# A change to a kernel

A Trainium2 kernel in Tile for eight cores. Each change is traced through the code before it is run; then its result is given, and at the end why.

## The inputs

From the reference program:

~~~python
kernel_name = 'mk_decoder_postln_d1_seqx_r4_f38077'
~~~

The reference program's inputs, by name, type and shape, before any split over the cores:

~~~text
x: bfloat16 [1, 2048, 256]
ctx_768: bfloat16 [1, 1601, 192]
L0_attn_Wr: bfloat16 [1024, 256]
L0_attn_br: bfloat16 [1024]
L0_attn_Wk: bfloat16 [1024, 256]
L0_attn_bk: bfloat16 [1024]
L0_attn_Wv: bfloat16 [1024, 256]
L0_attn_bv: bfloat16 [1024]
L0_attn_Wo: bfloat16 [256, 1024]
L0_attn_bo: bfloat16 [256]
L0_attn_time_decay: bfloat16 [1024]
L0_attn_U: bfloat16 [1024]
L0_xattn_ln1_g: bfloat16 [256]
L0_xattn_ln1_b: bfloat16 [256]
L0_xattn_ln2_g: bfloat16 [192]
L0_xattn_ln2_b: bfloat16 [192]
L0_xattn_Wq: bfloat16 [256, 256]
L0_xattn_bq: bfloat16 [256]
L0_xattn_Wk: bfloat16 [192, 256]
L0_xattn_bk: bfloat16 [256]
L0_xattn_Wv: bfloat16 [192, 256]
L0_xattn_bv: bfloat16 [256]
L0_xattn_Wo: bfloat16 [256, 256]
L0_xattn_bo: bfloat16 [256]
L0_ffn_w1: bfloat16 [1024, 256]
L0_ffn_conv_w: bfloat16 [1024, 1, 3]
L0_ffn_conv_b: bfloat16 [1024]
L0_ffn_w2: bfloat16 [256, 1024]
~~~

## The kernel

This version passes the check below. Parts that the changes do not touch are left out, as marked.

~~~python
import math
import concourse.tile as tile
from concourse import bass, mybir
from concourse.masks import make_identity
from concourse.replica_groups import get_cc_xor_peer_info
AF = mybir.ActivationFunctionType
ALU = mybir.AluOpType
AX = mybir.AxisListType
F32 = mybir.dt.float32
BF = mybir.dt.bfloat16
F16 = mybir.dt.float16
CORES = ("core_a", "core_b", "hbm")
EPS = 1e-5
_E = math.exp(-1.0 / 12.0)
EPS_R = _E / 2.0
EPS_K = _E + 0.3 * 1.0 / 11.0
EPS_V = _E
E_LO = math.exp(-20.0)
E_HI = math.exp(10.0)
RND = 1536.0
def input_shard_spec():
    return {
        "L0_ffn_w1": (CORES, None),
        "L0_ffn_conv_w": (CORES, None, None),
        "L0_ffn_w2": (None, CORES),
    }
def kernel(tc, ins, outs):
    nc = tc.nc
    G = [list(range(8))]
# ... lines 30 to 32 left out
    S = 1601
    ET = mybir.EngineType
    with tc.sbuf_pool(name="sb", bufs=1) as sb, tc.psum_pool(name="ps", bufs=8) as psp, tc.manual_schedule(
        engines={ET.PE, ET.DVE, ET.Activation, ET.SP, ET.Pool}
    ):
        def st(shape, dt, name):
            return sb.tile(shape, dt, name=name)
        def bank(shape, dt=F32):
            return psp.tile(shape, dt, name="b", tag="b")
# ... lines 42 to 51 left out
        ones = st([128, 512], BF, "ones")
# ... lines 53 to 61 left out
        wq = st([128, 2, 256], BF, "wq")
        wqT = st([128, 2, 256], BF, "wqT")
        wkxT = st([128, 2, 256], BF, "wkxT")
        wvxT = st([128, 2, 192], BF, "wvxT")
        wvx = st([128, 2, 256], BF, "wvx")
        wox = st([128, 2, 256], BF, "wox")
# ... lines 68 to 78 left out
        idb = st([128, 128], BF, "idb")
# ... lines 80 to 90 left out
        def crows(full, last):
            val = (pid_g < 6) * (pid_g * 256 + (full - last)) + last
            return nc.s_assert_within(val, 0, last, skip_runtime_bounds_check_because=why)
# ... lines 94 to 99 left out
        w2s = st([128, 2, 128], BF, "w2s")
# ... lines 101 to 114 left out
        brow = st([1, 1536], BF, "brow")
# ... lines 116 to 118 left out
        scratch = bank([128, 512])
        def spin(n, w=376):
            for _ in range(n):
                pe.matmul(scratch[:, 72 : 72 + w], lhsT=ones[:, 0:128], rhs=ones[:, 0:w], start=True, stop=True)
# ... lines 123 to 125 left out
        ones32 = st([128, 128], F32, "ones32")
# ... lines 127 to 134 left out
        bvo = st([128, 256], BF, "bvo")
# ... lines 136 to 175 left out
        def interp(o, e, lo, hi):
            v.scalar_tensor_tensor(o[:, :, lo:hi], xd[:, :, lo:hi], float(e), xT[:, :, bass.ds(xo + (2 + lo), hi - lo)], op0=ALU.mult, op1=ALU.add)
        v.tensor_tensor(xd[:], xT[:, :, bass.ds(xo, 256)], xT[:, :, bass.ds(xo + 2, 256)], op=ALU.subtract)
        interp(xk, EPS_K, 0, 128)
        v.tensor_scalar(rows[:], rows[:], k8[:, 6:7], None, op0=ALU.max)
        interp(xk, EPS_K, 128, 256)
        interp(xv, EPS_V, 0, 128)
        v.tensor_scalar(lw[:], ioi[:], k8[:, 3:4], k8[:, 4:5], op0=ALU.mult, op1=ALU.add)
        interp(xv, EPS_V, 128, 256)
        eu = st([128, 2, 1024], BF, "eu")
# ... lines 186 to 192 left out
        def k_mm(i):
            for b in range(2):
                zk[i, b] = bank([128, 512])
                for c in range(2):
                    pe.matmul(zk[i, b][:], lhsT=xk[:, c, tsl[i]], rhs=wkT[:, c, bsl[b]], start=(c == 0), stop=False)
            for b in range(2):
                r = slice(32 * b, 32 * b + 5)
                pe.matmul(zk[i, b][:], lhsT=lk[r, :], rhs=rows[r, bsl[b]], start=False, stop=True)
        def w_mm(i):
            for b in range(2):
                r = slice(32 * b, 32 * b + 5)
                pe.matmul(zk[i, b][:], lhsT=lw[r, tsl[i]], rhs=rows[r, bsl[b]], start=False, stop=True, skip_group_check=True)
        def v_mm(i):
            for b in range(2):
                zv[i, b] = bank([128, 512])
                for c in range(2):
                    pe.matmul(zv[i, b][:], lhsT=xv[:, c, tsl[i]], rhs=wvT[:, c, bsl[b]], start=(c == 0), stop=False)
            for b in range(2):
                r = slice(32 * b, 32 * b + 5)
                pe.matmul(zv[i, b][:], lhsT=lv[r, :], rhs=rows[r, bsl[b]], start=False, stop=True)
        def clip(t, i):
            v.tensor_scalar(t[:, i, :], t[:, i, :], E_HI, E_LO, op0=ALU.min, op1=ALU.max)
        cst = st([128, 2, 6], F32, "cst")
        cmv = st([128, 2, 2], F32, "cmv")
# ... lines 217 to 226 left out
        for i in range(2):
            v.bn_stats(cst[:, i, :], c_nat[:, i, :])
        for i in range(2):
            v.bn_aggr(cmv[:, i, :], cst[:, i, :])
        clip(eu, 0)
        v.tensor_scalar(cve[:], cmv[:, :, 1], EPS, None, op0=ALU.add)
        g.tensor_tensor(crs[:], cve[:], neghalf[:], op=ALU.pow)
        tri = st([128, 256], BF, "tri")
# ... lines 235 to 239 left out
        w_mm(1)
        a.copy(vv[:, 0, bsl[0]], zv[0, 0][:])
        v_mm(1)
        for i in range(2):
            for b in range(2):
                a.activation(ee[:, i, bsl[b]], zk[i, b][:], AF.Exp)
        a.copy(vv[:, 1, bsl[0]], zv[1, 0][:])
        interp(xr, EPS_R, 0, 256)
        clip(eu, 1)
        v.tensor_copy(vv[:, 0, bsl[1]], zv[0, 1][:])
        xc = st([128, 2, 256], BF, "xc")
        for i in range(2):
            v.tensor_scalar(xc[:, i, 0:192], c_nat[:, i, :], cmv[:, i, 0:1], crs[:, i : i + 1], op0=ALU.subtract, op1=ALU.mult)
        v.tensor_copy(xc[:, :, 192:256], xc[:, :, 128:192])
        v.tensor_reduce(tots[:, 16:17], w1s[:], axis=AX.X, op=ALU.add, apply_absolute_value=True)
        v.tensor_reduce(tots[:, 17:18], w2s[:].rearrange("p c h -> p (c h)"), axis=AX.X, op=ALU.add, apply_absolute_value=True)
        g.tensor_tensor(euv[:, 0, :], eu[:, 0, :], vv[:, 0, :], op=ALU.mult)
        clip(ee, 0)
# ... lines 258 to 263 left out
        def totals(q, src):
            for j in range(8):
                for i in range(2):
                    pe.matmul(
                        ptot[:, q * 8 + j : q * 8 + j + 1], lhsT=src[:, i, j * 128 : (j + 1) * 128], rhs=ones[:, 0:1],
                        start=(i == 0), stop=(i == 1),
                    )
        for j in range(0, 8, 2):
            if j == 6:
                totals(1, ee)
                totals(0, ev)
            z = bank([128, 2, 256])
            for h in range(2):
                js = slice((j + h) * 128, (j + h + 1) * 128)
                for c in range(2):
                    pe.matmul(z[:, h, :], lhsT=wrT[:, c, js], rhs=xr[:, c, :], start=(c == 0), stop=False)
                pe.matmul(z[:, h, :], lhsT=brr[:, js], rhs=ones[:, 0:256], start=False, stop=True)
            a.activation(sig[:, j : j + 2, :], z[:], AF.Tanh, scale=0.5)
        tot_all = st([128, 8, 18], F32, "tot_all")
        ctxT_all = st([128, 8, 512], BF, "ctxT_all")
        vp_all = st([128, 8, 514], BF, "vp_all")
        w1_all = st([128, 8, 768], BF, "w1_all")
        w2_all = st([128, 8, 256], BF, "w2_all")
        hl_all = st([128, 8, 4], BF, "hl_all")
        fin_all = [[st([128, 4, 256], BF, "fin_all%d%d" % (i, h)) for h in range(2)] for i in range(2)]
        v.tensor_copy(tots[:, 0:16], ptot)
        pct = bank([128, 2, 256], BF)
        for i in range(2):
            for c in range(2):
                pe.transpose(pct[:, c, i * 128 : (i + 1) * 128], xc[:, i, c * 128 : (c + 1) * 128], idb[:])
        a.preload_act_table_set("natural_log_exp_and_others")
        with tc.collective(
            replica_groups=G,
            shared_outs=[tot_all[:], ctxT_all[:], vp_all[:], w1_all[:], w2_all[:], hl_all[:]] + [f[:] for fs in fin_all for f in fs],
            sems=11,
        ) as cc:
            def allgather(dst, src, k):
                inc = cc.remote_dma_broadcast_einops(dst[:], src, remote_sem=cc.sems[k], repeat="R p f -> S p R f")
                cc.wait_inc(cc.sems[k], inc, acquire=[dst[:]])
            def peer(arm, rank):
                return get_cc_xor_peer_info(arm.logical - arm.logical % 8 + rank, rank, node_id_4=arm.node_id_4)
            sent = []
            def gather0(i, src, o):
                for arm in tc.SwitchCoreId([ET.Pool, ET.SP]):
# ... lines 308 to 314 left out
                    if rank == 0:
                        for h in range(2):
                            n = sum(bin(peer(arm, 4 * h + r).peer_dma_mask).count("1") for r in range(4))
                            cc.wait_inc(cc.sems[6 + 2 * i + h], n, acquire=[fin_all[i][h][:]])
                            sp.dma_start(out=o[:, 4 * h : 4 * h + 4, :], in_=fin_all[i][h][:])
                    sent.append(src)
                    n = bin(p.peer_dma_mask).count("1")
                    if i:
                        cc.wait_inc(done, 2 * n, acquire_for_writing=[sent[0], src], block_collective=True)
            allgather(tot_all, tots[:], 0)
            ab = []
            def ab_mm(j):
                js = slice(j * 128, (j + 1) * 128)
                t = bank([128, 2, 256])
                ab.append(t)
                for q, s1, s2 in ((1, ee, eu), (0, ev, euv)):
                    pe.matmul(t[:, q, :], lhsT=s1[:, 0, js], rhs=tri[:], start=True, stop=False)
                    pe.matmul(t[:, q, 128:256], lhsT=s1[:, 1, js], rhs=tri[:, 0:128], start=False, stop=False)
                    pe.matmul(t[:, q, 0:128], lhsT=s2[:, 0, js], rhs=idb[:], start=False, stop=False)
                    pe.matmul(t[:, q, 128:256], lhsT=s2[:, 1, js], rhs=idb[:], start=False, stop=True)
            cols = st([128, 12], F32, "cols")
            colb = st([128, 12], BF, "colb")
            ctxT = st([128, 2, 256], BF, "ctxT")
            tv = st([128, 4], BF, "tv")
            mw = st([128, 2, 256], BF, "mw")
            g2s = st([128, 2], F32, "g2s")
            us = st([128, 2], F32, "us")
            tmp = st([128, 16, 8], F32, "tmp")
            base = st([128, 16], F32, "base")
            wsum = st([128, 2], F32, "wsum")
            G1, B1, BQ, BV, G2, B2 = 0, 2, 4, 6, 8, 10
            v.tensor_tensor(euv[:, 1, :], eu[:, 1, :], vv[:, 1, :], op=ALU.mult)
            v.tensor_copy(ctxT[:], pct[:])
            allgather(ctxT_all, ctxT[:].rearrange("p c k -> p (c k)"), 1)
            ab_mm(0)
            ab_mm(1)
# ... lines 351 to 354 left out
            )
            v.tensor_reduce(base[:], tmp[:], axis=AX.X, op=ALU.add)
            v.tensor_reduce(wsum[:], tot_all[:, :, 16:18].rearrange("p r f -> p f r"), axis=AX.X, op=ALU.add)
            v.tensor_scalar(
                sig[:].rearrange("p j t -> p (j t)"), sig[:].rearrange("p j t -> p (j t)"), 0.5, 0.5, op0=ALU.mult, op1=ALU.add
            )
            lnB = st([128, 8, 256], F32, "lnB")
            rB = st([128, 8, 256], BF, "rB")
            rs = st([128, 8, 256], BF, "rs")
            P = st([128, 8, 256], BF, "P")
            def wo_mm(j):
                for i in range(2):
                    pe.matmul(
                        po[:, i, :], lhsT=P[:, j, tsl[i]], rhs=woT[:, j, :], start=False, stop=(j == 7), skip_group_check=True
                    )
            def ln_b(h):
                a.activation(lnB[:, h, :], ab[h][:, 1, :], AF.Ln, bias=base[:, 8 + h : 9 + h], scale=1.0)
            def exp_b(j):
                a.activation(rB[:, j : j + 2, :], lnB[:, j : j + 2, :], AF.Exp, scale=-1.0)
            def p_calc(j):
                v.tensor_tensor(rs[:, j : j + 2, :], rB[:, j : j + 2, :], sig[:, j : j + 2, :], op=ALU.mult)
                for h in (j, j + 1):
                    v.scalar_tensor_tensor(P[:, h, :], ab[h][:, 0, :], base[:, h : h + 1], rs[:, h, :], op0=ALU.add, op1=ALU.mult)
            pt = scratch[:, 452:456]
            pu = scratch[:, 456:458]
            pws = scratch[:, 450:452]
            wm = st([128, 2], F32, "wm")
            wi = st([128, 2], F32, "wi")
            pcb = scratch[:, 488:500].bitcast(BF)[:, 0:12]
            pe.transpose(pcb, vecB[:], idb[0:12, 0:12])
            po = bank([128, 2, 256])
            for i in range(2):
                pe.matmul(po[:, i, :], lhsT=ones[0:1, 0:128], rhs=brow[:, 0:256], start=(i == 0), stop=False, skip_group_check=True)
            for h in range(8):
                ln_b(h)
                if h > 0 and h % 2 == 0:
                    exp_b(h - 2)
                    p_calc(h - 2)
            exp_b(6)
            wo_mm(0)
            wo_mm(1)
            pwv = bank([128, 2, 192], BF)
            for e in range(2):
                es_ = slice(e * 128, (e + 1) * 128)
                for c in range(2):
                    pe.transpose(pwv[:, e, c * 128 : c * 128 + (128, 64)[c]], wvx[0 : (128, 64)[c], c, es_], idb[0 : (128, 64)[c], 0 : (128, 64)[c]])
            wo_mm(2)
            wo_mm(3)
            v.tensor_copy(cols[:], pcb)
            v.tensor_copy(colb[:], pcb)
            pwk = bank([128, 2, 192], BF)
            pwq = bank([128, 2, 256], BF)
            for e in range(2):
                es_ = slice(e * 128, (e + 1) * 128)
                for c in range(2):
                    pe.transpose(pwk[:, e, c * 96 : (c + 1) * 96], wkx[:, c, es_], idb[0:96, 0:96])
            wo_mm(4)
            wo_mm(5)
            for e in range(2):
                es_ = slice(e * 128, (e + 1) * 128)
                for c in range(2):
                    pe.transpose(pwq[:, e, c * 128 : (c + 1) * 128], wq[:, c, es_], idb[:])
            for e in range(2):
                for c in range(2):
                    pe.matmul(pt[:, e : e + 1], lhsT=wq[:, c, e * 128 : (e + 1) * 128], rhs=colb[:, B1 + c : B1 + c + 1], start=(c == 0), stop=(c == 1))
                pe.matmul(pt[:, 2 + e : 3 + e], lhsT=wvx[:, 0, e * 128 : (e + 1) * 128], rhs=colb[:, B2 : B2 + 1], start=True, stop=False)
                pe.matmul(pt[:, 2 + e : 3 + e], lhsT=wvx[0:64, 1, e * 128 : (e + 1) * 128], rhs=colb[0:64, B2 + 1 : B2 + 2], start=False, stop=True)
            pe.matmul(pws, lhsT=ones32[:], rhs=wsum[:], start=True, stop=True)
            a.copy(wvxT[:], pwv[:])
            a.copy(wkxT[:, :, 0:192], pwk[:])
            a.copy(wkxT[:, :, 192:256], pwk[:, :, 128:192])
            a.copy(wqT[:], pwq[:])
            p_calc(6)
            v.tensor_tensor(tv[:], pt, cols[:, BQ : BQ + 4], op=ALU.add)
            v.tensor_scalar(wm[:], pws, 1.0 / 262144.0, 1e-5, op0=ALU.mult, op1=ALU.max)
            v.reciprocal(wi[:], wm[:])
            v.tensor_scalar(g2s[:], cols[:, G2 : G2 + 2], 1.0 / 16.0, None, op0=ALU.mult)
            wo_mm(6)
            wo_mm(7)
            for c in range(2):
                for e in range(2):
                    pe.matmul(pu[:, c : c + 1], lhsT=wkxT[:, e, c * 128 : (c + 1) * 128], rhs=tv[:, e : e + 1], start=(e == 0), stop=(e == 1))
            pm = bank([128, 2, 256])
            for c in range(2):
                for e in range(2):
                    pe.matmul(pm[:, c, :], lhsT=wqT[:, e, c * 128 : (c + 1) * 128], rhs=wkxT[:, e, :], start=(e == 0), stop=(e == 1))
            pw = bank([128, 2, 256])
            for e in range(2):
                pe.matmul(pw[:, 0, :], lhsT=wvxT[:, e, 0:128], rhs=wox[:, e, :], start=(e == 0), stop=(e == 1))
            for e in range(2):
                pe.matmul(pw[0:64, 1, :], lhsT=wvxT[:, e, 128:192], rhs=wox[:, e, :], start=(e == 0), stop=(e == 1))
            pbv = bank([1, 256])
            for e in range(2):
                pe.matmul(pbv[:], lhsT=tv[:, 2 + e : 3 + e], rhs=wox[:, e, :], start=(e == 0), stop=False)
            pe.matmul(pbv[:], lhsT=ones[0:1, 0:1], rhs=brow[:, 256:512], start=False, stop=True)
            for c in range(2):
                a.activation(mw[:, c, :], pm[:, c, :], AF.Identity, scale=cols[:, G1 + c : G1 + c + 1])
            a.activation(wvo[:, 0, :], pw[:, 0, :], AF.Identity, scale=cols[:, G2 : G2 + 1])
            a.activation(wvo[0:64, 1, :], pw[0:64, 1, :], AF.Identity, scale=cols[0:64, G2 + 1 : G2 + 2])
            a.copy(bvo[0:1, :], pbv[:])
            def vp_mm(i):
                pe.matmul(pvp[:, i, :], lhsT=ctxT[:, 0, tsl[i]], rhs=wvo[:, 0, :], start=True, stop=False)
                pe.matmul(pvp[:, i, :], lhsT=ctxT[:, 1, tsl[i]], rhs=wvo[:, 1, :], start=False, stop=False)
                pe.matmul(pvp[:, i, :], lhsT=ones[:, 0:128], rhs=bvo[:], start=False, stop=True)
            def stats(r, name):
                s6 = st([128, 6], F32, name + "s6")
                mv = st([128, 2], F32, name + "mv")
                v.bn_stats(s6[:], r)
                v.bn_aggr(mv[:], s6[:])
                return mv
            wir = st([1, 128], BF, "wir")
            x1 = st([128, 2, 256], F32, "x1")
            x1hT = [st([128, 2, 128], BF, "x1hT%d" % i) for i in range(2)]
            r1 = [st([128, 256], F32, "r1_%d" % i) for i in range(2)]
            mv1, rst1x, rst1 = [], [], []
            x1h = [st([128, 256], BF, "x1h_%d" % i) for i in range(2)]
            qT = [[st([128, 128], BF, "qT%d%d" % (i, c)) for c in range(2)] for i in range(2)]
            q1 = st([128, 256], F16, "q1")
            cwf = st([128, 3], F32, "cwf")
            q1t = st([128, 3, 256], BF, "q1t")
            vv2 = [st([128, 2], F32, "vv2_%d" % i) for i in range(2)]
            for i in range(2):
                rst1x.append(st([128, 1], F32, "rst1x%d" % i))
                rst1.append(st([128, 1], F32, "rst1%d" % i))
                v.tensor_tensor(r1[i][:], po[:, i, :], x_nat[:, i, :], op=ALU.add)
                mv1.append(stats(r1[i][:], "l1_%d" % i))
                v.tensor_scalar(vv2[i][:, 1:2], mv1[i][:, 1:2], 1.0 + EPS, EPS * EPS, op0=ALU.mult, op1=ALU.add)
                g.tensor_tensor(rst1x[i][:], vv2[i][:, 1:2], neghalf[:, 0:1], op=ALU.pow)
            v.tensor_tensor(us[:], pu, g2s[:], op=ALU.mult)
            v.tensor_scalar(q1[:], w1s[:], wi[:, 0:1], RND, op0=ALU.mult, op1=ALU.add)
            v.tensor_scalar(x1h[0][:], r1[0][:], mv1[0][:, 0:1], rst1x[0][:], op0=ALU.subtract, op1=ALU.mult)
            v.tensor_scalar(q1[:], q1[:], RND - 1.0, RND + 1.0, op0=ALU.max, op1=ALU.min)
            v.tensor_copy(cwf[:], cws[:])
            v.tensor_scalar(wir[:], ones[0:1, 0:128], wi[0:1, 0:1], None, op0=ALU.mult)
            v.tensor_scalar(x1h[1][:], r1[1][:], mv1[1][:, 0:1], rst1x[1][:], op0=ALU.subtract, op1=ALU.mult)
            px1, pq = {}, {}
            def x1_t(i):
                px1[i] = bank([128, 2, 128], BF)
                for c in range(2):
                    pe.transpose(px1[i][:, c, :], x1h[i][:, c * 128 : (c + 1) * 128], idb[:])
                a.copy(x1hT[i][:], px1[i][:])
            def q_mm(i):
                for c2 in range(2):
                    pq[i, c2] = bank([128, 128])
                    for c in range(2):
                        pe.matmul(pq[i, c2][:], lhsT=mw[:, c, c2 * 128 : (c2 + 1) * 128], rhs=x1hT[i][:, c, :], start=(c == 0), stop=(c == 1))
                v.tensor_scalar(qT[i][0][:], pq[i, 0][:], g2s[:, 0:1], us[:, 0:1], op0=ALU.mult, op1=ALU.add)
                a.activation(qT[i][1][:], pq[i, 1][:], AF.Identity, scale=g2s[:, 1:2], bias=us[:, 1:2])
            spin(4)
            x1_t(0)
            pvp = bank([128, 2, 256])
            vp_mm(0)
            q_mm(0)
            vp_mm(1)
            x1_t(1)
            q_mm(1)
            a.copy(vp[:, :, 0:256], pvp[:])
            allgather(vp_all, vp[:].rearrange("p i n -> p (i n)"), 2)
            for k in range(3):
                v.tensor_scalar(q1t[:, k, :], q1[:], RND, cwf[:, k : k + 1], op0=ALU.subtract, op1=ALU.mult)
            pq1 = bank([128, 6, 128], BF)
            for k in range(3):
                for c in range(2):
                    pe.transpose(pq1[:, k * 2 + c, :], q1t[:, k, c * 128 : (c + 1) * 128], idb[:])
            w1t = st([128, 768], BF, "w1t")
            a.copy(w1t[:], pq1[:].rearrange("p k h -> p (k h)"))
            allgather(w1_all, w1t[:], 3)
            for i in range(2):
                v.tensor_scalar(vv2[i][:, 0:1], mv1[i][:, 1:2], EPS, None, op0=ALU.add)
                g.tensor_tensor(rst1[i][:], vv2[i][:, 0:1], neghalf[:, 0:1], op=ALU.pow)
            for i in range(2):
                g.tensor_scalar(x1[:, i, :], r1[i][:], mv1[i][:, 0:1], rst1[i][:], op0=ALU.subtract, op1=ALU.mult)
            q2 = st([128, 2, 128], F16, "q2")
            q2b = st([128, 2, 128], BF, "q2b")
            g.tensor_scalar(q2[:], w2s[:], wi[:, 1:2], RND, op0=ALU.mult, op1=ALU.add)
            g.tensor_scalar(q2[:], q2[:], RND - 1.0, RND + 1.0, op0=ALU.max, op1=ALU.min)
            g.tensor_scalar(q2b[:], q2[:], RND, None, op0=ALU.subtract)
            NCH = [512, 512, 512, S - 1536]
            NK = 13
            pT = st([128, NK, 256], BF, "pT")
            es = [st([128, 1664], BF, "es%d" % i) for i in range(2)]
            mx4 = [st([128, 4], F32, "mx4_%d" % i) for i in range(2)]
            nm = [st([128, 1], F32, "nm_%d" % i) for i in range(2)]
            tail = bank([128, 512])
            scs = [[None] * 4, [None] * 4]
            def score(i):
                def c0(n):
                    w = NCH[n]
                    if n < 3:
                        scs[i][n] = bank([128, 512])[:]
                        pe.matmul(
                            scs[i][n].rearrange("p (s k) -> p s k", s=2), lhsT=qT[i][0][:],
                            rhs=ctxT_all[:, 2 * n : 2 * n + 2, 0:256], start=True, stop=False,
                        )
                    else:
                        scs[i][n] = (tail if i == 0 else scratch)[:, 0:w]
                        pe.matmul(scs[i][n], lhsT=qT[i][0][:], rhs=ctxT_all[:, 6, 0:w], start=True, stop=False)
                def c1(n):
                    w = NCH[n]
                    h = slice(64 * (n % 2), 64 * (n % 2) + 64)
                    if n < 3:
                        pe.matmul(
                            scs[i][n].rearrange("p (s k) -> p s k", s=2), lhsT=qT[i][1][h, :],
                            rhs=ctxT_all[h, 2 * n : 2 * n + 2, 256:512], start=False, stop=True,
                        )
                    else:
                        pe.matmul(scs[i][n], lhsT=qT[i][1][h, :], rhs=ctxT_all[h, 6, 256 : 256 + w], start=False, stop=True)
                if i == 0:
                    order = ((c0, 0), (c1, 0), (c0, 1), (c1, 1), (c0, 2), (c0, 3), (c1, 2), (c1, 3))
                else:
                    order = ((c0, 3), (c1, 3), (c0, 0), (c0, 1), (c1, 0), (c1, 1), (c0, 2), (c1, 2))
                for f, n in order:
                    f(n)
            def smax(i):
                for n in ((0, 1, 2, 3), (3, 0, 1, 2))[i]:
                    v.reduce_max(mx4[i][:, n : n + 1], scs[i][n], axis=AX.X)
                v.tensor_reduce(nm[i][:], mx4[i][:], axis=AX.X, op=ALU.max, negate=True)
            def sexp(i):
                for n in range(4):
                    a.activation(es[i][:, n * 512 : n * 512 + NCH[n]], scs[i][n], AF.Exp, bias=nm[i][:], scale=1.0)
            score(0)
            smax(0)
            sexp(0)
            score(1)
            smax(1)
            pa = [None, None]
            pps = {}
            def trans(i, k4):
                ks = range(4 * k4, min(4 * k4 + 4, NK))
                pp = pps[i, k4] = bank([128, 4, 128], BF)
                for k in ks:
                    w = 128 if k < 12 else S - 1536
                    pe.transpose(pp[0:w, k - 4 * k4, :], es[i][:, k * 128 : k * 128 + w], idb[:])
            def pcopy(i, k4, f=v.tensor_copy):
                if k4 < 3:
                    f(pT[:, 4 * k4 : 4 * k4 + 4, tsl[i]], pps[i, k4][:])
                else:
                    f(pT[0 : S - 1536, 12, tsl[i]], pps[i, k4][0 : S - 1536, 0, :])
            def av(i, k4):
                if k4 == 0:
                    pa[i] = bank([128, 512])
                for k in range(4 * k4, min(4 * k4 + 4, NK)):
                    w = 128 if k < 12 else S - 1536
                    pe.matmul(
                        pa[i][:, 0:257], lhsT=pT[0:w, k, tsl[i]], rhs=vp_all[0:w, k // 2, (k % 2) * 257 : (k % 2) * 257 + 257],
                        start=(k == 0), stop=(k == NK - 1),
                    )
            xdq = [st([128, 256], BF, "xdq%d" % i) for i in range(2)]
            dd = [st([128, 256], F32, "dd%d" % i) for i in range(2)]
            rst2 = [st([128, 1], F32, "rst2_%d" % i) for i in range(2)]
            mxa = [st([128, 1], F32, "mxa%d" % i) for i in range(2)]
            def ln2a(i):
                rsum = st([128, 1], F32, "rsum%d" % i)
                r2 = st([128, 256], F32, "r2_%d" % i)
                s6 = st([128, 6], F32, "l2s6%d" % i)
                mv = st([128, 2], F32, "l2mv%d" % i)
                ve = st([128, 1], F32, "ve2_%d" % i)
                v.reciprocal(rsum[:], pa[i][:, 256:257])
                yield
                v.scalar_tensor_tensor(r2[:], pa[i][:, 0:256], rsum[:], x1[:, i, :], op0=ALU.mult, op1=ALU.add)
                yield
                v.bn_stats(s6[:], r2[:])
                yield
                v.bn_aggr(mv[:], s6[:])
                yield
                v.tensor_scalar(ve[:], mv[:, 1:2], EPS, None, op0=ALU.add)
                g.tensor_tensor(rst2[i][:], ve[:], neghalf[:, 0:1], op=ALU.pow)
                v.tensor_scalar(dd[i][:], r2[:], mv[:, 0:1], None, op0=ALU.subtract)
                yield
                v.tensor_reduce(mxa[i][:], dd[i][:], axis=AX.X, op=ALU.max, apply_absolute_value=True)
                yield
            def ln2b(i):
# ... lines 627 to 629 left out
                sr = st([128, 1], F32, "sr%d" % i)
                xq = st([128, 256], F16, "xq%d" % i)
                v.tensor_scalar(m5[:], mxa[i][:], rst2[i][:], 1e-5, op0=ALU.mult, op1=ALU.max)
                yield
                v.reciprocal(sc_[:], m5[:])
                v.tensor_scalar(dq[:], m5[:], 1.0 / 127.0, None, op0=ALU.mult)
                yield
                v.tensor_scalar(sr[:], sc_[:], 127.0, rst2[i][:], op0=ALU.mult, op1=ALU.mult)
                yield
                v.tensor_scalar(xq[:], dd[i][:], sr[:], RND, op0=ALU.mult, op1=ALU.add)
                yield
                v.tensor_scalar(xdq[i][:], xq[:], RND, dq[:], op0=ALU.subtract, op1=ALU.mult)
                yield
            def run(*gens):
                gens = list(gens)
                while gens:
                    for t in list(gens):
                        if next(t, StopIteration) is StopIteration:
                            gens.remove(t)
            for k4 in range(4):
                trans(0, k4)
            pcopy(0, 0, a.copy)
            sexp(1)
            a.preload_act_table_set("silu_and_others")
# ... lines 654 to 664 left out
            trans(1, 2)
            pcopy(1, 2, a.copy)
            trans(1, 3)
            pcopy(1, 3, a.copy)
            av(1, 1)
            run(ln2a(0))
            av(1, 2)
            av(1, 3)
            pq2 = bank([128, 2, 128], BF)
            for c in range(2):
                pe.transpose(pq2[:, c, :], q2b[:, c, :], idb[:])
            w2t = st([128, 256], BF, "w2t")
            a.copy(w2t[:], pq2[:].rearrange("p c h -> p (c h)"))
            allgather(w2_all, w2t[:], 4)
            w1v = w1_all[:].rearrange("p r (k h) -> p r k h", k=6)
            hb = [[bank([128, 512]) for _ in range(2)] for _ in range(2)]
            x2 = st([128, 2, 256], F32, "x2")
            x2T = st([128, 2, 258], BF, "x2T")
            hls = st([128, 4], BF, "hls")
            phl = scratch[:, 460:464]
            def tap(i, k, last, bs=(0, 1)):
                for b in bs:
                    for c in range(2):
                        pe.matmul(
                            hb[i][b][:].rearrange("p (r h) -> p r h", r=4), lhsT=x2T[:, c, i * 128 + k : i * 128 + k + 128],
                            rhs=w1v[:, 4 * b : 4 * b + 4, k * 2 + c, :], start=False, stop=(last and c == 1),
                        )
            for i in range(2):
                for b in range(2):
                    pe.matmul(hb[i][b][:], lhsT=wir[:], rhs=brow[:, 512 + 512 * b : 1024 + 512 * b], start=True, stop=False)
            def x2t(i):
                px = bank([128, 2, 128], BF)
                for c in range(2):
                    pe.transpose(px[:, c, :], xdq[i][:, c * 128 : (c + 1) * 128], idb[:])
                for c in range(2):
                    pe.matmul(phl[:, 2 * c + i : 2 * c + i + 1], lhsT=xdq[i][:, c * 128 : (c + 1) * 128], rhs=idb[:, 127 * i : 127 * i + 1], start=True, stop=True)
                a.copy(x2T[:, :, 1 + i * 128 : 129 + i * 128], px[:])
            spin(9)
            run(ln2a(1), ln2b(0))
            x2t(0)
            run(ln2b(1))
            tap(0, 1, False)
            x2t(1)
            v.tensor_copy(hls[:], phl)
            allgather(hl_all, hls[:], 5)
            for i in range(2):
                g.tensor_scalar(x2[:, i, :], dd[i][:], rst2[i][:], None, op0=ALU.mult)
            v.tensor_copy(hp[:, 1:9, :], hl_all[:])
            v.tensor_copy(x2T[:, :, 0:1], hp[:, bass.ds(pid_v, 1), :].rearrange("p s (c k) -> p (s c) k", c=2)[:, :, 1:2])
            v.tensor_copy(x2T[:, :, 257:258], hp[:, bass.ds(pid_v + 2, 1), :].rearrange("p s (c k) -> p (s c) k", c=2)[:, :, 0:1])
            tap(0, 2, False)
            tap(1, 1, False)
            tap(0, 0, True)
            for b in range(2):
                tap(1, 0, False, (b,))
                tap(1, 2, True, (b,))
            hs = [st([128, 1024], BF, "hs%d" % i) for i in range(2)]
            hq = [st([128, 1024], F16, "hq%d" % i) for i in range(2)]
            hqT = [st([128, 8, 128], BF, "hqT%d" % i) for i in range(2)]
            dqm = [st([128, 1], F32, "dqm%d" % i) for i in range(2)]
# ... lines 725 to 728 left out
            def silu(i):
                for b in range(2):
                    a.activation(hs[i][:, bsl[b]], hb[i][b][:], AF.Silu, scale=wm[:, 0:1])
            def hmax(i, b):
                v.tensor_reduce(mh[i][:, b : b + 1], hs[i][:, bsl[b]], axis=AX.X, op=ALU.max, apply_absolute_value=True)
            def hscale(i):
                v.tensor_scalar(mh1[i][:], mh[i][:, 0:1], mh[i][:, 1:2], 1e-5, op0=ALU.max, op1=ALU.max)
                v.tensor_scalar(dqh[i][:], mh1[i][:], 1.0 / 127.0, None, op0=ALU.mult)
                v.reciprocal(sch[i][:], dqh[i][:])
            def hquant(i, b, f=v):
                if f is v:
                    v.tensor_scalar(hq[i][:, bsl[b]], hs[i][:, bsl[b]], sch[i][:], RND, op0=ALU.mult, op1=ALU.add)
                else:
                    a.activation(hq[i][:, bsl[b]], hs[i][:, bsl[b]], AF.Copy, scale=sch[i][:], bias=RND)
            ph, pf = {}, {}
            def ht(i):
                for b in range(2):
                    ph[i, b] = bank([128, 4, 128], F16)
                    for r in range(4):
                        pe.transpose(ph[i, b][:, r, :], hq[i][:, (4 * b + r) * 128 : (4 * b + r + 1) * 128], idh[:])
            def w2_mm(i, rs=range(8)):
                if 0 in rs:
                    pf[i] = bank([128, 256])
                for r in rs:
                    pe.matmul(pf[i][:], lhsT=hqT[i][:, r, :], rhs=w2_all[:, r, :], start=(r == 0), stop=(r == 7))
            o = outs[0][0].rearrange("(r a p) c -> a p r c", p=128, a=2)
            def ln3(i):
                r3 = st([128, 256], F32, "r3_%d" % i)
                v.scalar_tensor_tensor(r3[:], pf[i][:], dqm[i][:], x2[:, i, :], op0=ALU.mult, op1=ALU.add)
                yield
                s6 = st([128, 6], F32, "l3s6%d" % i)
                mv = st([128, 2], F32, "l3mv%d" % i)
                v.bn_stats(s6[:], r3[:])
                yield
                v.bn_aggr(mv[:], s6[:])
                yield
                ve = st([128, 1], F32, "ve3_%d" % i)
                rst = st([128, 1], F32, "rst3_%d" % i)
                v.tensor_scalar(ve[:], mv[:, 1:2], EPS, None, op0=ALU.add)
                g.tensor_tensor(rst[:], ve[:], neghalf[:, 0:1], op=ALU.pow)
                yield
                fo = st([128, 256], BF, "fo%d" % i)
                v.tensor_scalar(fo[:], r3[:], mv[:, 0:1], rst[:], op0=ALU.subtract, op1=ALU.mult)
                gather0(i, fo[:], o[i])
                yield
# ... lines 774 to 778 left out
            for b in range(2):
                hquant(0, b)
            v.tensor_tensor(dqm[0][:], dqh[0][:], wm[:, 1:2], op=ALU.mult)
            hmax(1, 0)
            hmax(1, 1)
            hscale(1)
            for b in range(2):
                hquant(1, b)
            v.tensor_tensor(dqm[1][:], dqh[1][:], wm[:, 1:2], op=ALU.mult)
            ht(0)
            for b in range(2):
                a.activation(hqT[0][:, 4 * b : 4 * b + 4, :], ph[0, b][:], AF.Copy, bias=-RND)
            w2_mm(0)
            t = [ln3(0), ln3(1)]
            next(t[0])
            ht(1)
            a.activation(hqT[1][:, 0:4, :], ph[1, 0][:], AF.Copy, bias=-RND)
            v.tensor_scalar(hqT[1][:, 4:8, :], ph[1, 1][:], RND, None, op0=ALU.subtract)
            w2_mm(1)
            for k in (0, 0, 0, 1, 0, 1, 1, 1, 1):
                next(t[k])
~~~

## The check

Each version is built for the chip and then run in the instruction-level simulator with its race detector on. The run must end, and the outputs must be finite and agree with the reference within bounds. A version can fail by a data race, a semaphore race, a deadlock, NaN or inf, wrong values, a read of memory that it has not written, or a refusal by the build. The simulator fills memory that was never written with NaN and refuses most reads of bytes that still belong to an earlier tile. Tile gives a tile its slot at its first write; tiles of one tag take their slots in the order in which the code first writes them, while other ready work may be reordered; a deadlock over slots is found when the kernel is built. The race detector takes semaphore waits and drains, with what follows from them, as order. Queue order serves between TensorE's matmuls and transposes, except in the row-tile case below; on another engine it does not order a compute instruction's write after an earlier compute instruction's read, whatever the distance. It also counts as data races, when nothing orders them, two engines on one PSUM bank and 32-partition quadrant, reads included; two matmuls from different row tiles of one tiling mode into one bank and quadrant; and two Pool instructions in which different Q7 cores both read or both write the same 16 partitions, the cores being counted from each operand's start partition. A wait on an engine's compute instruction covers its earlier compute instructions. Most reads of SBUF or PSUM bytes last written under another tensor's name are refused, padding included.

## Change 1, to the kernel above

~~~diff
--- before.py
+++ after.py
@@ -414,35 +414,31 @@
                 es_ = slice(e * 128, (e + 1) * 128)
                 for c in range(2):
                     pe.transpose(pwq[:, e, c * 128 : (c + 1) * 128], wq[:, c, es_], idb[:])
-            for e in range(2):
-                for c in range(2):
-                    pe.matmul(pt[:, e : e + 1], lhsT=wq[:, c, e * 128 : (e + 1) * 128], rhs=colb[:, B1 + c : B1 + c + 1], start=(c == 0), stop=(c == 1))
-                pe.matmul(pt[:, 2 + e : 3 + e], lhsT=wvx[:, 0, e * 128 : (e + 1) * 128], rhs=colb[:, B2 : B2 + 1], start=True, stop=False)
-                pe.matmul(pt[:, 2 + e : 3 + e], lhsT=wvx[0:64, 1, e * 128 : (e + 1) * 128], rhs=colb[0:64, B2 + 1 : B2 + 2], start=False, stop=True)
-            pe.matmul(pws, lhsT=ones32[:], rhs=wsum[:], start=True, stop=True)
             a.copy(wvxT[:], pwv[:])
             a.copy(wkxT[:, :, 0:192], pwk[:])
             a.copy(wkxT[:, :, 192:256], pwk[:, :, 128:192])
             a.copy(wqT[:], pwq[:])
             p_calc(6)
-            v.tensor_tensor(tv[:], pt, cols[:, BQ : BQ + 4], op=ALU.add)
-            v.tensor_scalar(wm[:], pws, 1.0 / 262144.0, 1e-5, op0=ALU.mult, op1=ALU.max)
-            v.reciprocal(wi[:], wm[:])
-            v.tensor_scalar(g2s[:], cols[:, G2 : G2 + 2], 1.0 / 16.0, None, op0=ALU.mult)
             wo_mm(6)
             wo_mm(7)
-            for c in range(2):
-                for e in range(2):
-                    pe.matmul(pu[:, c : c + 1], lhsT=wkxT[:, e, c * 128 : (c + 1) * 128], rhs=tv[:, e : e + 1], start=(e == 0), stop=(e == 1))
             pm = bank([128, 2, 256])
             for c in range(2):
                 for e in range(2):
                     pe.matmul(pm[:, c, :], lhsT=wqT[:, e, c * 128 : (c + 1) * 128], rhs=wkxT[:, e, :], start=(e == 0), stop=(e == 1))
+            for e in range(2):
+                for c in range(2):
+                    pe.matmul(pt[:, e : e + 1], lhsT=wq[:, c, e * 128 : (e + 1) * 128], rhs=colb[:, B1 + c : B1 + c + 1], start=(c == 0), stop=(c == 1))
+                pe.matmul(pt[:, 2 + e : 3 + e], lhsT=wvx[:, 0, e * 128 : (e + 1) * 128], rhs=colb[:, B2 : B2 + 1], start=True, stop=False)
+                pe.matmul(pt[:, 2 + e : 3 + e], lhsT=wvx[0:64, 1, e * 128 : (e + 1) * 128], rhs=colb[0:64, B2 + 1 : B2 + 2], start=False, stop=True)
+            pe.matmul(pws, lhsT=ones32[:], rhs=wsum[:], start=True, stop=True)
             pw = bank([128, 2, 256])
             for e in range(2):
                 pe.matmul(pw[:, 0, :], lhsT=wvxT[:, e, 0:128], rhs=wox[:, e, :], start=(e == 0), stop=(e == 1))
             for e in range(2):
                 pe.matmul(pw[0:64, 1, :], lhsT=wvxT[:, e, 128:192], rhs=wox[:, e, :], start=(e == 0), stop=(e == 1))
+            for c in range(2):
+                for e in range(2):
+                    pe.matmul(pu[:, c : c + 1], lhsT=wkxT[:, e, c * 128 : (c + 1) * 128], rhs=tv[:, e : e + 1], start=(e == 0), stop=(e == 1))
             pbv = bank([1, 256])
             for e in range(2):
                 pe.matmul(pbv[:], lhsT=tv[:, 2 + e : 3 + e], rhs=wox[:, e, :], start=(e == 0), stop=False)
@@ -456,37 +452,45 @@
                 pe.matmul(pvp[:, i, :], lhsT=ctxT[:, 0, tsl[i]], rhs=wvo[:, 0, :], start=True, stop=False)
                 pe.matmul(pvp[:, i, :], lhsT=ctxT[:, 1, tsl[i]], rhs=wvo[:, 1, :], start=False, stop=False)
                 pe.matmul(pvp[:, i, :], lhsT=ones[:, 0:128], rhs=bvo[:], start=False, stop=True)
-            def stats(r, name):
-                s6 = st([128, 6], F32, name + "s6")
-                mv = st([128, 2], F32, name + "mv")
-                v.bn_stats(s6[:], r)
-                v.bn_aggr(mv[:], s6[:])
-                return mv
             wir = st([1, 128], BF, "wir")
             x1 = st([128, 2, 256], F32, "x1")
             x1hT = [st([128, 2, 128], BF, "x1hT%d" % i) for i in range(2)]
             r1 = [st([128, 256], F32, "r1_%d" % i) for i in range(2)]
-            mv1, rst1x, rst1 = [], [], []
             x1h = [st([128, 256], BF, "x1h_%d" % i) for i in range(2)]
             qT = [[st([128, 128], BF, "qT%d%d" % (i, c)) for c in range(2)] for i in range(2)]
             q1 = st([128, 256], F16, "q1")
             cwf = st([128, 3], F32, "cwf")
             q1t = st([128, 3, 256], BF, "q1t")
             vv2 = [st([128, 2], F32, "vv2_%d" % i) for i in range(2)]
-            for i in range(2):
-                rst1x.append(st([128, 1], F32, "rst1x%d" % i))
-                rst1.append(st([128, 1], F32, "rst1%d" % i))
+            l6 = [st([128, 6], F32, "l1s6%d" % i) for i in range(2)]
+            mv1 = [st([128, 2], F32, "l1mv%d" % i) for i in range(2)]
+            rst1x = [st([128, 1], F32, "rst1x%d" % i) for i in range(2)]
+            rst1 = [st([128, 1], F32, "rst1%d" % i) for i in range(2)]
+            def r1_sum(i):
                 v.tensor_tensor(r1[i][:], po[:, i, :], x_nat[:, i, :], op=ALU.add)
-                mv1.append(stats(r1[i][:], "l1_%d" % i))
+            def r1_var(i):
+                v.bn_aggr(mv1[i][:], l6[i][:])
                 v.tensor_scalar(vv2[i][:, 1:2], mv1[i][:, 1:2], 1.0 + EPS, EPS * EPS, op0=ALU.mult, op1=ALU.add)
                 g.tensor_tensor(rst1x[i][:], vv2[i][:, 1:2], neghalf[:, 0:1], op=ALU.pow)
+            def x1_hat(i):
+                v.tensor_scalar(x1h[i][:], r1[i][:], mv1[i][:, 0:1], rst1x[i][:], op0=ALU.subtract, op1=ALU.mult)
+            r1_sum(0)
+            v.bn_stats(l6[0][:], r1[0][:])
+            r1_sum(1)
+            r1_var(0)
+            v.bn_stats(l6[1][:], r1[1][:])
+            v.tensor_tensor(tv[:], pt, cols[:, BQ : BQ + 4], op=ALU.add)
+            v.tensor_scalar(wm[:], pws, 1.0 / 262144.0, 1e-5, op0=ALU.mult, op1=ALU.max)
+            r1_var(1)
+            x1_hat(0)
+            v.tensor_scalar(g2s[:], cols[:, G2 : G2 + 2], 1.0 / 16.0, None, op0=ALU.mult)
+            v.reciprocal(wi[:], wm[:])
             v.tensor_tensor(us[:], pu, g2s[:], op=ALU.mult)
             v.tensor_scalar(q1[:], w1s[:], wi[:, 0:1], RND, op0=ALU.mult, op1=ALU.add)
-            v.tensor_scalar(x1h[0][:], r1[0][:], mv1[0][:, 0:1], rst1x[0][:], op0=ALU.subtract, op1=ALU.mult)
+            x1_hat(1)
             v.tensor_scalar(q1[:], q1[:], RND - 1.0, RND + 1.0, op0=ALU.max, op1=ALU.min)
             v.tensor_copy(cwf[:], cws[:])
             v.tensor_scalar(wir[:], ones[0:1, 0:128], wi[0:1, 0:1], None, op0=ALU.mult)
-            v.tensor_scalar(x1h[1][:], r1[1][:], mv1[1][:, 0:1], rst1x[1][:], op0=ALU.subtract, op1=ALU.mult)
             px1, pq = {}, {}
             def x1_t(i):
                 px1[i] = bank([128, 2, 128], BF)
@@ -500,35 +504,23 @@
                         pe.matmul(pq[i, c2][:], lhsT=mw[:, c, c2 * 128 : (c2 + 1) * 128], rhs=x1hT[i][:, c, :], start=(c == 0), stop=(c == 1))
                 v.tensor_scalar(qT[i][0][:], pq[i, 0][:], g2s[:, 0:1], us[:, 0:1], op0=ALU.mult, op1=ALU.add)
                 a.activation(qT[i][1][:], pq[i, 1][:], AF.Identity, scale=g2s[:, 1:2], bias=us[:, 1:2])
-            spin(4)
+            spin(1)
             x1_t(0)
             pvp = bank([128, 2, 256])
             vp_mm(0)
             q_mm(0)
+            x1_t(1)
             vp_mm(1)
-            x1_t(1)
             q_mm(1)
             a.copy(vp[:, :, 0:256], pvp[:])
             allgather(vp_all, vp[:].rearrange("p i n -> p (i n)"), 2)
             for k in range(3):
                 v.tensor_scalar(q1t[:, k, :], q1[:], RND, cwf[:, k : k + 1], op0=ALU.subtract, op1=ALU.mult)
-            pq1 = bank([128, 6, 128], BF)
-            for k in range(3):
-                for c in range(2):
-                    pe.transpose(pq1[:, k * 2 + c, :], q1t[:, k, c * 128 : (c + 1) * 128], idb[:])
-            w1t = st([128, 768], BF, "w1t")
-            a.copy(w1t[:], pq1[:].rearrange("p k h -> p (k h)"))
-            allgather(w1_all, w1t[:], 3)
             for i in range(2):
                 v.tensor_scalar(vv2[i][:, 0:1], mv1[i][:, 1:2], EPS, None, op0=ALU.add)
                 g.tensor_tensor(rst1[i][:], vv2[i][:, 0:1], neghalf[:, 0:1], op=ALU.pow)
             for i in range(2):
                 g.tensor_scalar(x1[:, i, :], r1[i][:], mv1[i][:, 0:1], rst1[i][:], op0=ALU.subtract, op1=ALU.mult)
-            q2 = st([128, 2, 128], F16, "q2")
-            q2b = st([128, 2, 128], BF, "q2b")
-            g.tensor_scalar(q2[:], w2s[:], wi[:, 1:2], RND, op0=ALU.mult, op1=ALU.add)
-            g.tensor_scalar(q2[:], q2[:], RND - 1.0, RND + 1.0, op0=ALU.max, op1=ALU.min)
-            g.tensor_scalar(q2b[:], q2[:], RND, None, op0=ALU.subtract)
             NCH = [512, 512, 512, S - 1536]
             NK = 13
             pT = st([128, NK, 256], BF, "pT")
@@ -573,6 +565,18 @@
                 for n in range(4):
                     a.activation(es[i][:, n * 512 : n * 512 + NCH[n]], scs[i][n], AF.Exp, bias=nm[i][:], scale=1.0)
             score(0)
+            pq1 = bank([128, 6, 128], BF)
+            for k in range(3):
+                for c in range(2):
+                    pe.transpose(pq1[:, k * 2 + c, :], q1t[:, k, c * 128 : (c + 1) * 128], idb[:])
+            w1t = st([128, 768], BF, "w1t")
+            a.copy(w1t[:], pq1[:].rearrange("p k h -> p (k h)"))
+            allgather(w1_all, w1t[:], 3)
+            q2 = st([128, 2, 128], F16, "q2")
+            q2b = st([128, 2, 128], BF, "q2b")
+            g.tensor_scalar(q2[:], w2s[:], wi[:, 1:2], RND, op0=ALU.mult, op1=ALU.add)
+            g.tensor_scalar(q2[:], q2[:], RND - 1.0, RND + 1.0, op0=ALU.max, op1=ALU.min)
+            g.tensor_scalar(q2b[:], q2[:], RND, None, op0=ALU.subtract)
             smax(0)
             sexp(0)
             score(1)
~~~

### Trace

1. Hunks in order.
 - Hunk 1a: the `pt` and `pws` matmuls (PE, columns 450:456 of `scratch`) move from before the ACT copies to after the `pm` matmuls.
 - Hunk 1b: the DVE writes of `tv`, `wm`, `wi`, `g2s` leave their place after `p_calc(6)`.
 - Hunk 1c: the `pu` matmuls (PE, `scratch[:, 456:458]`, operands `wkxT`, `tv`) move to after the `pw` matmuls, just before `pbv`.
 - Hunk 2a: `stats` is dissolved into `r1_sum`, `bn_stats`, `r1_var`, `x1_hat`, with tiles `l6`, `mv1`, `rst1x`, `rst1` made up front.
 - Hunk 2b: the writes of `tv`, `wm`, `g2s`, `wi` reappear among those DVE lines.
 - Hunk 3: `spin(4)` becomes `spin(1)`; `x1_t(1)` and `vp_mm(1)` swap; the `pq1`, `w1t`, `allgather(w1_all...)` and `q2` blocks leave.
 - Hunk 4: those blocks reappear between `score(0)` and `smax(0)`; tag `b` is first written in a new order there.

2. Hunk 1a: do the moved `pt` matmuls disturb an open group? Each column group is issued whole. `pt[:, 0:1]` takes c=0 with start and c=1 with stop; then `pt[:, 2:3]` takes start on partitions 0:128 and stop on 0:64; e=1 repeats this on columns 1 and 3; `pws` is one matmul. By the Trainium skill's PSUM page, a starting matmul clears the bits of its bank, not the data, so a finished neighbouring column keeps its sum. `po` and `pm` lie in other banks. `colb`, `wq`, `wvx` and `wsum` are all written earlier than the new place. This part closes on `start=(c == 0), stop=(c == 1)` run back to back.

3. Hunks 1b and 1c: who writes `tv` before its readers? In the old text `v.tensor_tensor(tv[:], pt, cols[:, BQ : BQ + 4], op=ALU.add)` stands before `wo_mm(6)`, and both readers, `pu` and `pbv`, come later. In the new text the order of lines is as follows:
 - `tv = st([128, 4], BF, "tv")` makes the tile and writes nothing.
 - The `pm` matmuls, then `pt`, `pws`, then `pw`.
 - `pe.matmul(pu[:, c : c + 1], lhsT=wkxT[:, e, c * 128 : (c + 1) * 128], rhs=tv[:, e : e + 1], ...)`, first trip c=0, e=0, reading `tv[:, 0:1]`; last trip c=1, e=1, reading `tv[:, 1:2]`.
 - `pe.matmul(pbv[:], lhsT=tv[:, 2 + e : 3 + e], rhs=wox[:, e, :], ...)`, reading `tv[:, 2:3]` and `tv[:, 3:4]`.
 - The ACT work on `mw`, `wvo`, `bvo`, then the definition of `vp_mm`, then the new tiles.
 - `r1_sum(0)`, `bn_stats`, `r1_sum(1)`, `r1_var(0)`, `bn_stats`, and only now the write of `tv`.

4. Could the later line still serve the earlier matmuls because DVE and PE run in parallel? Tile derives read-after-write from the history of accesses as the code issues them. When the `pu` matmul is recorded, `tv` has no writer in that history, so no wait on DVE is attached. The later DVE write is then ordered after those reads as write-after-read, which is the reverse of what the values need. Holding the engines in code order with `tc.manual_schedule` adds no edge from a later write to an earlier read.

5. Is there another writer of `tv`? Of the printed lines that name it, only the creation, the `pu` and `pbv` operands and the one `tensor_tensor` do so. No printed memset covers it. The left-out lines 351 to 354 are followed by a `)` closing a call before the `base` reduction, and cannot be read here. `tv` depends on `pt`, which is written only by the later matmuls, so a useful value cannot exist there. The slot rule makes it sharper: the tile gets its slot at its first write, and at the `pu` matmul there has been none. The read meets bytes with no written content under this name. The fault is on every schedule.

6. Are `wm`, `wi`, `g2s` affected likewise? `wm` is written before `v.reciprocal(wi[:], wm[:])`, `wi` before `q1`, and `g2s` before `us`. Readers of `g2s` in `q_mm` and of `wi[:, 1:2]` in `q2` come later. `mw` and `wvo` scale by `cols`, not by these. These close on the line order in hunk 2.

7. Hunk 2a: each `r1_var(i)` follows its own `bn_stats(l6[i])`, and `x1_hat(i)` follows the Pool `pow` that writes `rst1x[i]`. The sequence is 0: sum, stats, var, hat; 1: sum, stats, var, hat. `po` is finished by `wo_mm(7)` beforehand. The split keeps every operand written first.

8. Hunk 3: `x1_t(1)` reads `x1h[1]`, written by `x1_hat(1)` above. `vp_mm(1)` writes `pvp`, whose half 0 group is closed. `spin(1)` writes columns 72:448 of `scratch`, below 450, so `pu` data is untouched.

9. Hunk 4: does the new order starve the eight slots? At `pq1` the live banks are `scratch`, `tail`, three of `scs[0]`, then `pq1`, six in all. In `score(1)` two more bring eight; the third needs a release. `a.copy(w1t[:], ...)` frees `pq1` and stands before `sexp(0)` on ACT, depending only on PE transposes of `q1t`, which DVE wrote before `smax(0)`. The count closes. `q1t`, `idb`, `w2s`, `wi` are written before use, and `w1_all` is first read much later in `tap`.

10. Weighing: every change but one closes. The `pu` and `pbv` matmuls read `tv` before the only printed line that writes it. This precedes any numeric consequence: NaN in `us`, `bvo` and the output would only follow if the read were let through, and a cycle over the missing slot at build is a smaller possibility. The forecast is a failure on a read of memory that has not been written.

Verdict before the run: it reads memory that it has not written, or goes out of bounds (chance of passing: 4 in 100).

### Result

The version read memory that it had not written, or went out of bounds.

~~~text
concourse.bass_interp.WorkerFailure: Worker process crashed during simulation: 1 (exit code 1), 2 (exit code 1), 3 (exit code 1), 4 (exit code 1), 5 (exit code 1), 6 (exit code 1), 7 (exit code 1), 8 (exit code 1)
Worker 1 raised RuntimeError: Attempt to read data for sbuf tensor tv_419 (id: 76) accessed memory that's uninitialized
(The other workers' errors are in this exception's `raised`, and on stderr.)
~~~

## Trying a fix

Steps 3 and 5 found it: the message's `tv_419` is the tile `tv`, read by the `pu` and `pbv` matmuls before its only printed write. The repair must issue that write after the `pt` matmuls and before `pu`; the new PE order can stay.

~~~diff
--- before.py
+++ after.py
@@ -432,4 +432,5 @@
                 pe.matmul(pt[:, 2 + e : 3 + e], lhsT=wvx[0:64, 1, e * 128 : (e + 1) * 128], rhs=colb[0:64, B2 + 1 : B2 + 2], start=False, stop=True)
             pe.matmul(pws, lhsT=ones32[:], rhs=wsum[:], start=True, stop=True)
+            v.tensor_tensor(tv[:], pt, cols[:, BQ : BQ + 4], op=ALU.add)
             pw = bank([128, 2, 256])
             for e in range(2):
@@ -480,5 +481,4 @@
             r1_var(0)
             v.bn_stats(l6[1][:], r1[1][:])
-            v.tensor_tensor(tv[:], pt, cols[:, BQ : BQ + 4], op=ALU.add)
             v.tensor_scalar(wm[:], pws, 1.0 / 262144.0, 1e-5, op0=ALU.mult, op1=ALU.max)
             r1_var(1)
~~~

`pt` and `cols` are written before the new place, so both readers of `tv` find a writer. On DVE the line follows `p_calc(6)`, which needs none of these matmuls, so no cycle arises. `wm` reads `pws` after the `pu` starts, which clear bits but not data. Tiles and banks stay as counted: eight at most in `score(1)`. The remaining risk is a hidden second fault in the moved blocks or left-out lines. Chance of passing: 90 in 100.

The patched version passed the check.

The run confirms that the moved `tv` write cures the fault and that the new PE order and bank order can stay; the patched version was not run on a chip. The patch takes back one part of the change: on DVE `tv` again stands ahead of `r1_sum(0)`, so that work queues behind the wait for the `pt` matmuls. The `pu` and `pbv` reads could instead be issued after the later write, but still ahead of the lines that read `pu` and `pbv`, with `a.copy(bvo[0:1, :], pbv[:])` moved along. The parts were not tested singly.

## Why change 1 failed

The rule comes from the check, which refuses a matmul's read of bytes that nothing has written, and from Tile, which takes dependencies in issue order: a read gets no wait for a write issued after it. Before the change the `tv` line stood ahead of `wo_mm(6)`, and that place alone protected both readers.

A chip would be harmed too: with no wait for the write, the matmuls would take whatever bytes lie there, and `us` and `bvo` would carry them into the scores and values (not run).

The trace in hindsight. Step 3 decided it, and steps 4 and 5 hold: they closed the ways out, a wait by dependency and another printed writer. Step 5 set left-out lines 351 to 354 aside without guessing. The message settles the doubt left in step 10: the build gave a program, so the missing slot caused no cycle at build, and the simulator stopped at the read rather than letting NaN through. The pass of the patched version, which keeps the new bank order and the swapped `x1_t(1)`, is consistent with steps 8 and 9. No second fault showed.

To carry over. When a block of writes on one engine is moved later in a Tile kernel, look up every reader of each tile written there, on the other engines as well, and check that its line still comes after the write.
